# A change to a kernel

A Trainium2 kernel in raw Bass. Each change is traced through the code before it is run; then its result is given, and at the end why.

## The inputs

The reference program's inputs, by name, type and shape:

~~~text
x: float32 [16, 64, 512]
ctx_4096: float32 [16, 64, 512]
fside_Bx32xSxS2_0: float32 [16, 32, 64, 64]
mask_1x1xSxS2_ff0: float32 [1, 1, 64, 64]
mask_BxSxS2_bk0: bool [16, 64, 64]
L0_attn_w_qkv: float32 [512, 6144]
L0_attn_w_o: float32 [4096, 512]
L0_xattn_Wq: float32 [512, 512]
L0_xattn_Wk: float32 [512, 128]
L0_xattn_Wv: float32 [512, 128]
L0_xattn_Wo: float32 [512, 512]
L0_ffn_W_up: float32 [512, 512]
L0_ffn_gate_w: float32 [4, 512]
L0_ffn_expert_bias: float32 [4]
L0_ffn_lora_A: float32 [4, 8, 512]
L0_ffn_lora_B: float32 [4, 512, 8]
L1_attn_eta: float32 [1]
L1_xattn_Wq: float32 [512, 4096]
L1_xattn_Wk: float32 [512, 512]
L1_xattn_Wv: float32 [512, 512]
L1_xattn_Wo: float32 [4096, 512]
L1_ffn_W_base: float32 [512, 512]
L1_ffn_b_base: float32 [512]
L1_ffn_W_router: float32 [8, 512]
L1_ffn_A: float32 [8, 16, 512]
L1_ffn_B: float32 [8, 512, 16]
L2_attn_wq: float32 [512, 512]
L2_attn_bq: float32 [512]
L2_attn_wk: float32 [512, 128]
L2_attn_bk: float32 [128]
L2_attn_wv: float32 [512, 128]
L2_attn_bv: float32 [128]
L2_xattn_q_proj_w: float32 [4096, 512]
L2_xattn_k_proj_w: float32 [1024, 512]
L2_xattn_v_proj_w: float32 [1024, 512]
L2_xattn_o_proj_w: float32 [512, 4096]
L2_xattn_q_norm_w: float32 [128]
L2_xattn_k_norm_w: float32 [128]
L2_ffn_Wq: float32 [64, 512]
L2_ffn_Wr: float32 [48, 64]
L2_ffn_aux_keys: float32 [128, 64]
L2_ffn_aux_values: float32 [128, 512]
L2_ffn_Wvd: float32 [32, 512]
L2_ffn_Wvu: float32 [512, 32]
L2_ffn_Wu1: float32 [128, 512]
L2_ffn_bu1: float32 [128]
L2_ffn_Wu2: float32 [1, 128]
L2_ffn_bu2: float32 [1]
L2_ffn_gate_w1: float32 []
L2_ffn_gate_bias: float32 []
L2_ffn_log_rel: float32 [128]
L3_attn_Wqkv: float32 [512, 544]
L3_attn_Wo: float32 [512, 512]
L3_xattn_Wq: float32 [512, 4096]
L3_xattn_Wk: float32 [512, 4096]
L3_xattn_Wv: float32 [512, 4096]
L3_xattn_Wo: float32 [4096, 512]
L3_ffn_W_org: float32 [512, 512]
L3_ffn_lora_down: float32 [8, 512, 64]
L3_ffn_lora_up: float32 [8, 64, 512]
L3_ffn_lora_keys: float32 [8, 128]
L3_ffn_Wq: float32 [128, 512]
~~~

## The kernel

This version passes the check below. Parts that the changes do not touch are left out, as marked.

~~~python
from contextlib import ExitStack
import math
import numpy as np
import concourse.bass as bass
from concourse import mybir
F32 = mybir.dt.float32
F32R = mybir.dt.float32r
U8 = mybir.dt.uint8
ALU = mybir.AluOpType
ACT = mybir.ActivationFunctionType
AX = mybir.AxisListType
P = 128
BATCH, SEQ, DIM = 16, 64, 512
TOKENS = BATCH * SEQ
CH = DIM // P
TILES = TOKENS // P
HEADS = 32
HD = 128
# ... lines 19 to 25 left out
KV = 8
NR = HEADS // KV
# ... lines 28 to 36 left out
        self.sem, self.begin = sem, begin
    def at(self, n):
        return self.begin + n
class Signals:
    def __init__(self, nc, ctx):
# ... lines 42 to 49 left out
        self.q_done = released("q_done")
        self.k_done = released("k_done")
        self.v_done = released("v_done")
# ... lines 53 to 57 left out
        self.staged = released("staged")
        self.kd_done = released("kd_done")
# ... lines 60 to 75 left out
        self.k_ready = plain("k_ready")
        self.v_ready = plain("v_ready")
# ... lines 78 to 86 left out
        self.rope_step = plain("rope_step")
# ... lines 88 to 128 left out
class Steps:
    def __init__(self, signal, before=0):
        self.of, self.before, self.n = signal, before, 0
    def count(self):
        self.n += 1
        return self.of.sem
    def so_far(self):
        return self.of.at(self.before + self.n)
# ... lines 137 to 158 left out
def norm_vector(nc, dve, g):
    n, steps = g.norm, Steps(g.sig.norm_step)
# ... lines 161 to 180 left out
        bank = g.bank[t % 2]
# ... lines 182 to 194 left out
def wide_attention(nc, g, name, last, w_qo, w_kv, kv_heads, keys, scale, bias=None, mask=None,
                   q_norm=None, k_norm=None, key_mask=None):
    sig, feat, x, bank = g.sig, g.feat, g.x, g.bank
    both, rms = keys == "both", q_norm is not None
# ... lines 199 to 204 left out
    with ExitStack() as ctx:
# ... lines 206 to 276 left out
        with nc.Block() as block:
            @block.sync
            def _(sp):
# ... lines 280 to 303 left out
                with sp.Fori(0, rounds - 1) as i:
                    for n in range(2):
                        sp.wait_ge(sig.o_split.sem, sig.o_split.at(2 * i + n + 1))
                        load_q(2 * i + n + 1)
                        if both and n == 0:
                            sp.wait_ge(sig.k_done.sem, sig.k_done.at(UNITS * i + UNITS))
                            sp.wait_ge(sig.v_done.sem, sig.v_done.at(UNITS * i + UNITS))
# ... lines 311 to 352 left out
            def _(pe):
                def group_in(i, slot):
                    pe.wait_ge(landed(slot).sem, landed(slot).at(per_group * (i + 1)))
                def project_q(i, n):
                    uu, slot, u = BODY * i + n, n // UNITS, n % UNITS
                    if u == 0 and per_group and not rms:
                        group_in(i, slot)
                    for j in range(2):
                        if u == 0:
                            pe.wait_ge(sig.q_split.sem, sig.q_split.at(4 * i + 2 * slot + j + 1))
                        pe.wait_ge(sig.q_done.sem, sig.q_done.at(2 * uu - 1 + j))
                        for hh in range(2):
                            h = 2 * j + hh
                            for c in range(CH):
                                at = (h * CH + c) * HD
                                for n_part, (wp, fp) in enumerate(parts):
                                    mm = nc.tensor.matmul(
                                        bank[j][:, hh * UT:(hh + 1) * UT].rearrange("p (b s) -> p b s", b=UB),
                                        wqo[:, wp, at:at + HD], own[:, fp, c, UB * u:UB * u + UB, :],
                                        start=(c == 0 and n_part == 0), stop=(c == CH - 1 and n_part == 2))
                        mm.then_inc(sig.q_ready.sem, 1)
                def project_k(i, n):
                    slot, u = (0 if both else n // UNITS), n % UNITS
                    kr = k_round(i, n)
                    if both and n == 0:
                        pe.wait_ge(sig.kv_in.sem, sig.kv_in.at(16 * (i + 1)))
                    if rms:
                        pe.wait_ge(sig.keys_taken.sem, sig.keys_taken.at(kr))
                    else:
                        pe.wait_ge(sig.k_done.sem, sig.k_done.at(kbanks * kr))
                    if both or kbanks == 2:
                        pe.wait_ge(sig.v_done.sem, sig.v_done.at(kbanks * kr))
                    if rms:
                        if u == 0:
                            group_in(i, slot)
                        for tt in range(2):
                            for c in range(CH):
                                mm = nc.tensor.matmul(
                                    bank[2][:, tt * HD:(tt + 1) * HD],
                                    feat[:, keys, c, UB * u + 2 * tt:UB * u + 2 * tt + 2, :],
                                    wkv[:, slot, c * HD:(c + 1) * HD], start=(c == 0), stop=(c == CH - 1))
                        mm.then_inc(sig.k_ready.sem, 1)
                        return
                    for h in range(kv_heads):
                        for c in range(CH):
                            w = wkv[:, slot, c * kdim + h * HD:c * kdim + (h + 1) * HD]
                            if both:
                                mm = nc.tensor.matmul(bank[2][:, :].rearrange("p (b k s) -> p b k s", k=2, s=SEQ), w,
                                                      feat[:, :, c, UB * u:UB * u + UB, :].rearrange(
                                                          "p k b s -> p b k s"),
                                                      start=(c == 0), stop=(c == CH - 1))
                            else:
                                out = bank[2 + h // 2][:, (h % 2) * UT:(h % 2 + 1) * UT]
                                mm = nc.tensor.matmul(out.rearrange("p (b s) -> p b s", b=UB), w,
                                                      feat[:, keys, c, UB * u:UB * u + UB, :],
                                                      start=(c == 0), stop=(c == CH - 1))
                        if h % 2 == 1 or kv_heads == 1:
                            mm.then_inc(sig.k_ready.sem, 1)
                def project_v(i, n):
                    slot, u = (0 if both else n // UNITS), n % UNITS
                    kr = k_round(i, n)
                    off = CH * kdim
                    if both or kbanks == 2:
                        pe.wait_ge(sig.k_done.sem, sig.k_done.at(kbanks * (kr + 1)))
                    else:
                        pe.wait_ge(sig.v_done.sem, sig.v_done.at(kr))
                    if both:
                        for b in range(UB):
                            for c in range(CH):
                                for k in (CTX, SELF):
                                    mm = nc.tensor.matmul(
                                        value_bank[k * SEQ:(k + 1) * SEQ, b * HD:(b + 1) * HD],
                                        feat[:, k, c, UB * u + b, :], wkv[:, slot, off + c * HD:off + (c + 1) * HD],
                                        start=(c == 0), stop=(c == CH - 1))
                        mm.then_inc(sig.v_ready.sem, 1)
                        return
                    for tt in range(2):
                        for c in range(CH):
                            out = bank[2 + tt][:, :] if kbanks == 2 else bank[3][:, tt * HD:(tt + 1) * HD]
                            mm = nc.tensor.matmul(
                                out, feat[:, keys, c, UB * u + 2 * tt:UB * u + 2 * tt + 2, :],
                                wkv[:, slot, off + c * kdim:off + (c + 1) * kdim],
                                start=(c == 0), stop=(c == CH - 1))
                        if kbanks == 2 or tt == 1:
                            mm.then_inc(sig.v_ready.sem, 1)
# ... lines 438 to 453 left out
                def scores(i, n):
                    uu, u = BODY * i + n, n % UNITS
                    pe.wait_ge(sig.q_done.sem, sig.q_done.at(2 * uu + 2))
# ... lines 457 to 476 left out
                def turn_probs(i, n):
                    uu = BODY * i + n
                    for half in range(halves):
                        pe.wait_ge(sig.p_ready.sem, sig.p_ready.at(halves * uu + half + 1))
                        pe.wait_ge(sig.pt_done.sem, sig.pt_done.at(halves * uu + half))
                        for blk in range(4):
                            mm = nc.tensor.transpose(bank[5][:, blk * P:(blk + 1) * P],
                                                     probs[:, half, blk * P:(blk + 1) * P], g.ident[:])
                        mm.then_inc(sig.pt_ready.sem, 1)
                def weighted_values(i, n):
                    uu, u, par = BODY * i + n, n % UNITS, n % 2
                    pe.wait_ge(sig.pt_done.sem, sig.pt_done.at(halves * (uu + 1)))
                    if n < UNITS or not both:
                        pe.wait_ge(sig.v_done.sem, sig.v_done.at(kbanks * (k_round(i, n) + 1)))
                    pe.wait_ge(sig.added.sem, sig.added.at(2 * uu))
                    for b2 in range(2):
                        for bp in range(2):
                            out = bank[6 + b2]
                            if both:
                                mm = nc.tensor.matmul(out[:, bp * UT:(bp + 1) * UT], v[:, u, 2 * bp + b2, :],
                                                      p_t[:, bp, b2 * UT:(b2 + 1) * UT], start=True, stop=True)
                                continue
                            rows = slice(b2 * SEQ, (b2 + 1) * SEQ)
                            if kv_heads == 1:
                                mm = nc.tensor.matmul(out[:, bp * UT:(bp + 1) * UT], v[rows, par, bp, :],
                                                      p_t[rows, 0, bp * UT:(bp + 1) * UT], start=True, stop=True)
                                continue
                            for h in range(GH):
                                mm = nc.tensor.matmul(
                                    out[:, bp * UT + h * SEQ:bp * UT + (h + 1) * SEQ],
                                    v[rows, par, bp, h * HD:(h + 1) * HD],
                                    p_t[rows, 0, bp * UT + h * SEQ:bp * UT + (h + 1) * SEQ], start=True, stop=True)
                        mm.then_inc(sig.o_ready.sem, 1)
# ... lines 510 to 523 left out
                def step(front, back):
                    new_keys = front and (front[1] < UNITS or not both)
                    if front and rms:
                        project_k(*front)
                    if front:
                        project_q(*front)
                    if new_keys and not rms:
                        project_k(*front)
                    if back:
                        turn_probs(*back)
                    if new_keys:
                        project_v(*front)
                    if back:
                        weighted_values(*back)
# ... lines 538 to 548 left out
            def _(act):
                def queries(i, n):
                    uu = BODY * i + n
                    for j in range(2):
                        act.wait_ge(sig.q_ready.sem, sig.q_ready.at(2 * uu + j + 1))
                        if rms:
# ... lines 555 to 557 left out
                            nc.scalar.mul(q_t[:, 2 * j:2 * j + 2, :].rearrange("p h s -> p (h s)"),
                                          bank[j][:, :], q_w[:, 0:1]).then_inc(sig.q_done.sem, 1)
                        else:
                            nc.scalar.copy(q_t[:, 2 * j:2 * j + 2, :].rearrange("p h s -> p (h s)"),
                                           bank[j][:, :]).then_inc(sig.q_done.sem, 1)
                def keys_out(i, n):
                    kr = k_round(i, n)
                    if rms:
                        act.wait_ge(sig.k_ready.sem, sig.k_ready.at(kr + 1))
# ... lines 567 to 572 left out
                    for j in range(kbanks):
                        act.wait_ge(sig.k_ready.sem, sig.k_ready.at(kbanks * kr + j + 1))
# ... lines 575 to 636 left out
            def _(dve):
                head_steps = Steps(sig.dve_step)
# ... lines 639 to 662 left out
                def values(i, n):
                    kr = k_round(i, n)
                    for j in range(kbanks):
                        dve.wait_ge(sig.v_ready.sem, sig.v_ready.at(kbanks * kr + j + 1))
# ... lines 667 to 672 left out
                        nc.vector.tensor_copy(dst, src).then_inc(sig.v_done.sem, 1)
# ... lines 674 to 688 left out
                def softmax(i, n):
                    uu = BODY * i + n
                    for half in range(halves):
                        steps = Steps(sig.dve_step, head + per_unit * uu + before_exp * half)
# ... lines 693 to 738 left out
                    for half in range(halves):
                        steps = Steps(sig.dve_step, head + per_unit * uu + before_exp * halves + after_exp * half)
# ... lines 741 to 790 left out
def narrow_attention(nc, g, name, last, weights, keys, scale, bias=None, rope=None, out_proj=True):
    sig, feat, x, bank = g.sig, g.feat, g.x, g.bank
    nbody = 2
    rounds = TILES // nbody
    blocks = KV // 2
    wk_at, wv_at, wo_at = CH * DIM, CH * (DIM + P), CH * (DIM + 2 * P)
    vcols = 2 * (ND + 1)
    with ExitStack() as ctx:
# ... lines 799 to 801 left out
        ks = sb("ks", [P, 2, CH, P])
        q_t = sb("q_t", [P, 2, NR, P])
# ... lines 804 to 814 left out
        attn = sb("attn", [P, HEADS, ND])
        attn_t = sb("attn_t", [P, NR, P])
        if bias is not None:
            bias_sb = sb("bias", [P, NR, 512])
        if rope is not None:
            consts = sb("consts", [P, rope.shape[1]])
            rot = consts[:, 0:P]
            cos, sin = consts[:, P:P + SEQ], consts[:, P + SEQ:P + 2 * SEQ]
            at = P + 2 * SEQ
            q_bias, k_bias, v_bias = consts[:, at:at + NR], consts[:, at + NR:at + NR + 1], \
                consts[:, at + NR + 1:at + NR + 1 + P]
            turned_q = sb("turned_q", [P, NR * P])
            turned_k = sb("turned_k", [P, P])
        loads = 16 * (3 + (bias is not None) + (rope is not None))
        score_bank_free = sig.s_read if bias is not None else sig.shifted
        o_banks = (bank[3], bank[7])
        def o_block(r, jj):
            n = r * blocks + jj
            return (o_banks[0], n) if r < NR - 1 else (o_banks[1], n - (NR - 1) * blocks)
        def pipeline(engine, step):
            step(None, (0, 0), None)
            step((0, 0), (0, 1), None)
            with engine.Fori(0, rounds - 1) as i:
                step((i, 1), (i + 1, 0), (i, 0))
                step((i + 1, 0), (i + 1, 1), (i, 1))
            step((rounds - 1, 1), None, (rounds - 1, 0))
            step(None, None, (rounds - 1, 1))
        def own_batches(i, n):
            return bass.ds(2 * (nbody * i + n), 2)
        with nc.Block() as block:
            @block.sync
            def _(sp):
                sp.dma_start(head_of[:], g.t["head_of"]).then_inc(sig.small_in.sem, 16)
                sp.dma_start(half_of[:], g.t["half_of"]).then_inc(sig.small_in.sem, 16)
                if rope is not None:
                    sp.dma_start(consts[:], rope).then_inc(sig.small_in.sem, 16)
                sp.dma_start(w[:], weights).then_inc(sig.small_in.sem, 16)
                if bias is not None:
                    sp.dma_start(bias_sb[:].rearrange("p r c -> p (r c)"), bias).then_inc(sig.small_in.sem, 16)
                if last:
                    norm_sync(nc, sp, g)
            @block.gpsimd
            def _(pool):
# ... lines 858 to 880 stand in the diff
                    mm.then_inc(sig.k_ready.sem, 1)
                def project_q(i, n, chunks):
                    uu = nbody * i + n
                    if chunks[0] == 0:
                        if out_proj:
                            pe.wait_ge(sig.added.sem, sig.added.at(uu - 1))
                        if rope is not None:
                            pe.wait_ge(sig.kd_done.sem, sig.kd_done.at(uu))
                        pe.wait_ge(sig.q_done.sem, sig.q_done.at(uu))
                    for r in chunks:
                        for c in range(CH):
                            mm = nc.tensor.matmul(bank[0][:, r * P:(r + 1) * P].rearrange("p (b s) -> p b s", b=2),
                                                  w[:, c * DIM + r * P:c * DIM + (r + 1) * P],
                                                  feat[:, SELF, c, own_batches(i, n), :],
                                                  start=(c == 0), stop=(c == CH - 1))
                    if chunks[-1] == NR - 1:
                        mm.then_inc(sig.q_ready.sem, 1)
                def rotate(i, n):
                    uu = nbody * i + n
                    pe.wait_ge(sig.q_done.sem, sig.q_done.at(uu + 1))
                    nc.tensor.matmul(bank[1][:, :], rot, q_t[:, n % 2, :, :].rearrange("p r s -> p (r s)"),
                                     start=True, stop=True)
                    nc.tensor.matmul(bank[0][:, 0:P], rot, k_t[:], start=True, stop=True).then_inc(
                        sig.rotated.sem, 1)
                def scores(i, n, r):
                    uu = nbody * i + n
                    if r == 0:
                        pe.wait_ge(sig.kd_done.sem, sig.kd_done.at(uu + 1))
                        if rope is None:
                            pe.wait_ge(sig.q_done.sem, sig.q_done.at(uu + 1))
                    ss = NR * uu + r
                    pe.wait_ge(score_bank_free.sem, score_bank_free.at(ss - 1))
                    for b in range(2):
                        mm = nc.tensor.matmul(bank[4 + r % 2][b * SEQ:(b + 1) * SEQ, :],
                                              q_t[:, n % 2, r, b * SEQ:(b + 1) * SEQ],
                                              k_diag[:, n % 2, b, :, :].rearrange("p h k -> p (h k)"),
                                              start=True, stop=True)
                    mm.then_inc(sig.s_ready.sem, 1)
                def turn_probs(i, n, r):
                    ss = NR * (nbody * i + n) + r
                    pe.wait_ge(sig.exp_done.sem, sig.exp_done.at(ss + 1))
                    pe.wait_ge(sig.pt_done.sem, sig.pt_done.at(ss))
                    for jj in range(blocks):
                        mm = nc.tensor.transpose(bank[6][:, jj * P:(jj + 1) * P],
                                                 probs[:, r % 2, jj * P:(jj + 1) * P], g.ident[:])
                    mm.then_inc(sig.pt_ready.sem, 1)
                def weighted_values(i, n, r):
                    uu = nbody * i + n
                    ss = NR * uu + r
                    if r == 0:
                        pe.wait_ge(sig.v_done.sem, sig.v_done.at(uu + 1))
                        pe.wait_ge(sig.o_done.sem, sig.o_done.at(uu))
                    pe.wait_ge(sig.pt_done.sem, sig.pt_done.at(ss + 1))
                    for jj in range(blocks):
                        ob, at_block = o_block(r, jj)
                        for b in range(2):
                            mm = nc.tensor.matmul(
                                ob[b * SEQ:(b + 1) * SEQ, at_block * vcols:(at_block + 1) * vcols],
                                p_t[:, jj * P + b * SEQ:jj * P + (b + 1) * SEQ],
                                v_diag[:, n % 2, b, jj, :, :].rearrange("p h d -> p (h d)"),
                                start=True, stop=True)
                    if r == NR - 1:
                        mm.then_inc(sig.o_ready.sem, 1)
                def turn_output(i, n):
                    uu = nbody * i + n
                    pe.wait_ge(sig.o_done.sem, sig.o_done.at(uu + 1))
                    pe.wait_ge(sig.attn_taken.sem, sig.attn_taken.at(uu))
                    for r in range(NR):
                        mm = nc.tensor.transpose(bank[1][:, r * P:(r + 1) * P],
                                                 attn[:, r * KV:(r + 1) * KV, :].rearrange("p h d -> p (h d)"),
                                                 g.ident[:])
                    mm.then_inc(sig.attn_turned.sem, 1)
                def project_out(i, n, queries_too):
                    uu = nbody * i + n
                    pe.wait_ge(sig.attn_taken.sem, sig.attn_taken.at(uu + 1))
                    if queries_too:
                        pe.wait_ge(sig.q_done.sem, sig.q_done.at(uu + 2))
                    for r in range(NR):
                        mm = nc.tensor.matmul(bank[0][:, :], attn_t[:, r, :],
                                              w[:, wo_at + r * DIM:wo_at + (r + 1) * DIM],
                                              start=(r == 0), stop=(r == NR - 1))
                    mm.then_inc(sig.y_ready.sem, 1)
                pe.wait_ge(sig.small_in.sem, sig.small_in.at(loads))
                def step(unit, ahead, back):
                    late = rope is None
                    if unit:
                        scores(*unit, 0)
                        scores(*unit, 1)
# ... lines 969 to 975 stand in the diff
                        weighted_values(*unit, 0)
                    if back and out_proj:
                        project_out(*back, unit is not None)
                    if ahead and not late:
                        project_q(*ahead, range(NR))
                    if unit:
# ... lines 982 to 999 stand in the diff
            @block.scalar
            def _(act):
                def stage(i, n):
                    nc.scalar.copy(ks[:, n % 2, :, :].rearrange("p c (b s) -> p c b s", s=SEQ),
                                   feat[:, keys, :, own_batches(i, n), :]).then_inc(sig.staged.sem, 1)
                def queries(i, n):
                    uu = nbody * i + n
                    act.wait_ge(sig.q_ready.sem, sig.q_ready.at(uu + 1))
                    if rope is None:
                        nc.scalar.copy(q_t[:, n % 2, :, :].rearrange("p r s -> p (r s)"), bank[0][:, :]).then_inc(
                            sig.q_done.sem, 1)
                        return
                    for r in range(NR):
                        nc.scalar.activation(q_t[:, n % 2, r, :], bank[0][:, r * P:(r + 1) * P], ACT.Identity,
                                             bias=q_bias[:, r:r + 1])
                    nc.scalar.activation(k_t[:], bank[2][:, 0:P], ACT.Identity, bias=k_bias).then_inc(
                        sig.q_done.sem, 1)
                def exponentials(i, n, r):
                    ss = NR * (nbody * i + n) + r
                    act.wait_ge(sig.shifted.sem, sig.shifted.at(ss + 1))
                    nc.scalar.activation(probs[:, r % 2, :], shifted[:, r % 2, :], ACT.Exp,
                                         scale=1.0 if bias is not None else scale).then_inc(sig.exp_done.sem, 1)
                def turned(i, n, r):
                    ss = NR * (nbody * i + n) + r
                    act.wait_ge(sig.pt_ready.sem, sig.pt_ready.at(ss + 1))
                    nc.scalar.copy(p_t[:], bank[6][:, :]).then_inc(sig.pt_done.sem, 1)
                def output(i, n):
                    uu = nbody * i + n
                    act.wait_ge(sig.attn_turned.sem, sig.attn_turned.at(uu + 1))
                    nc.scalar.copy(attn_t[:].rearrange("p r s -> p (r s)"), bank[1][:, :]).then_inc(
                        sig.attn_taken.sem, 1)
                act.wait_ge(sig.small_in.sem, sig.small_in.at(loads))
                def step(unit, ahead, back):
                    if ahead:
                        stage(*ahead)
                    if unit:
                        exponentials(*unit, 0)
                    if back and out_proj:
                        output(*back)
                    if unit:
                        exponentials(*unit, 1)
                        turned(*unit, 0)
                        exponentials(*unit, 2)
                    if ahead and rope is not None:
                        queries(*ahead)
                    if unit:
                        turned(*unit, 1)
                        exponentials(*unit, 3)
                        turned(*unit, 2)
                        turned(*unit, 3)
                    if ahead and rope is None:
                        queries(*ahead)
                pipeline(act, step)
                if not last:
                    norm_scalar(nc, act, g)
            @block.vector
# ... lines 1056 to 1066 stand in the diff
                        dve.wait_ge(sig.rope_step.sem, steps.so_far())
                        vals = v_sum[:]
                    nc.vector.tensor_tensor(
                        v_diag[:, n % 2, :, :, :, 0:ND].rearrange("p b j h d -> p (b j) h d"),
                        vals.rearrange("p (bj h d) -> p bj h d", h=2, d=ND),
                        over(half_of[:], (1, 2 * blocks), (3, ND)), ALU.mult).then_inc(sig.v_done.sem, 1)
# ... lines 1073 to 1080 stand in the diff
                                                bank[1][:, :].rearrange("p (a s) -> p a s", s=SEQ),
                                                over(sin, (1, 2 * NR)), ALU.mult).then_inc(steps.count(), 1)
                        nc.vector.tensor_tensor(turned_k[:].rearrange("p (a s) -> p a s", s=SEQ),
                                                bank[0][:, 0:P].rearrange("p (a s) -> p a s", s=SEQ),
                                                over(sin, (1, 2)), ALU.mult).then_inc(steps.count(), 1)
                        q_rows = own_q.rearrange("p r (b s) -> p (r b) s", s=SEQ)
                        k_rows = k_t[:].rearrange("p (b s) -> p b s", s=SEQ)
                        nc.vector.tensor_tensor(q_rows, q_rows, over(cos, (1, 2 * NR)), ALU.mult).then_inc(
                            steps.count(), 1)
                        nc.vector.tensor_tensor(k_rows, k_rows, over(cos, (1, 2)), ALU.mult).then_inc(
                            steps.count(), 1)
                        dve.wait_ge(sig.rope_step.sem, steps.so_far())
                        q_flat = own_q.rearrange("p r s -> p (r s)")
                        nc.vector.tensor_tensor(q_flat, q_flat, turned_q[:], ALU.add).then_inc(steps.count(), 1)
                        nc.vector.tensor_tensor(k_t[:], k_t[:], turned_k[:], ALU.add).then_inc(steps.count(), 1)
                        dve.wait_ge(sig.rope_step.sem, steps.so_far())
                        key = k_t[:]
                    for b in range(2):
                        ins = nc.vector.tensor_tensor(k_diag[:, n % 2, b, :, :],
                                                      over(key[:, b * SEQ:(b + 1) * SEQ], (1, KV)),
                                                      over(head_of[:], (2, SEQ)), ALU.mult)
                    ins.then_inc(sig.kd_done.sem, 1)
                def softmax(i, n, r):
                    ss = NR * (nbody * i + n) + r
                    dve.wait_ge(sig.s_ready.sem, sig.s_ready.at(ss + 1))
                    raw = bank[4 + r % 2][:, :]
                    sh = shifted[:, r % 2, :]
                    m = mx[:, r % 2, :]
                    src = raw
                    if bias is not None:
                        nc.vector.scalar_tensor_tensor(sh, raw, scale, bias_sb[:, r, :], ALU.mult, ALU.add).then_inc(
                            sig.s_read.sem, 1)
                        dve.wait_ge(sig.s_read.sem, sig.s_read.at(ss + 1))
                        src = sh
                    rows = src.rearrange("p (h k) -> p h k", k=SEQ)
                    nc.vector.tensor_reduce(m, rows, AX.X, ALU.max).then_inc(sig.row_max.sem, 1)
                    dve.wait_ge(sig.row_max.sem, sig.row_max.at(ss + 1))
                    nc.vector.tensor_tensor(sh.rearrange("p (h k) -> p h k", k=SEQ), rows, over(m, (2, SEQ)),
                                            ALU.subtract).then_inc(sig.shifted.sem, 1)
                def normalise(i, n):
                    uu = nbody * i + n
                    steps = Steps(sig.row_sum, 2 * uu)
                    dve.wait_ge(sig.o_ready.sem, sig.o_ready.at(uu + 1))
                    first = (NR - 1) * KV
                    parts = [(o_banks[0][:, 0:first * (ND + 1)], 0, first),
                             (o_banks[1][:, 0:KV * (ND + 1)], first, HEADS)]
                    for ob, lo, hi in parts:
                        rows = ob.rearrange("p (h d) -> p h d", d=ND + 1)
                        nc.vector.reciprocal(recip[:, lo:hi], rows[:, :, ND]).then_inc(steps.count(), 1)
                    dve.wait_ge(sig.row_sum.sem, steps.so_far())
                    for ob, lo, hi in parts:
                        rows = ob.rearrange("p (h d) -> p h d", d=ND + 1)
                        ins = nc.vector.tensor_tensor(attn[:, lo:hi, :], rows[:, :, 0:ND],
                                                      over(recip[:, lo:hi], (2, ND)), ALU.mult)
                    ins.then_inc(sig.o_done.sem, 1)
                    if not out_proj:
                        dve.wait_ge(sig.o_done.sem, sig.o_done.at(uu + 1))
                        tile = x[:, bass.ds(uu, 1), :].rearrange("p t (k r d) -> p (t r) k d", k=KV, r=NR)
                        nc.vector.tensor_tensor(tile, tile, attn[:].rearrange("p (r k) d -> p r k d", r=NR),
                                                ALU.add).then_inc(sig.added.sem, 1)
                def add(i, n):
                    uu = nbody * i + n
                    dve.wait_ge(sig.y_ready.sem, sig.y_ready.at(uu + 1))
                    tile = x[:, bass.ds(uu, 1), :].rearrange("p t c -> p (t c)")
                    nc.vector.tensor_tensor(tile, tile, bank[0][:, :], ALU.add).then_inc(sig.added.sem, 1)
                head = Steps(sig.dve_step)
                dve.wait_ge(sig.small_in.sem, sig.small_in.at(loads))
                nc.vector.memset(v_diag[:], 0.0).then_inc(head.count(), 1)
                dve.wait_ge(sig.dve_step.sem, head.so_far())
                for par in range(2):
                    for h in range(2):
                        nc.vector.tensor_copy(v_diag[:, par, :, :, h, ND:ND + 1].rearrange("p b j d -> p (b j) d"),
                                              over(half_of[:, h:h + 1], (1, 2 * blocks))).then_inc(head.count(), 1)
                dve.wait_ge(sig.dve_step.sem, head.so_far())
                def step(unit, ahead, back):
                    if back:
                        normalise(*back)
                    if unit:
                        softmax(*unit, 0)
                        softmax(*unit, 1)
                    if ahead and rope is None:
                        spread_values(*ahead)
                        spread_keys(*ahead)
                    if unit:
# ... lines 1165 to 1176 stand in the diff
def routed_ffn(nc, g, name, last, weights, low, experts, rank, chosen, scaling, expert_bias=None, out_bias=None):
    sig, feat, x, bank = g.sig, g.feat, g.x, g.bank
    er = experts * rank
    cols = DIM + experts + er
    per_bank = 512 // er
    with ExitStack() as ctx:
        def sb(what, shape, dt=F32):
            return ctx.enter_context(nc.sbuf_tensor(f"{name}_{what}", shape, dt))
        w = sb("w", [P, CH, cols])
        up = sb("up", [er, DIM])
        before = sb("before", [P, experts, experts])
        logits = sb("logits", [P, TILES, experts])
        larger = sb("larger", [P, TILES, experts, experts])
        equal = sb("equal", [P, TILES, experts, experts])
        place = sb("place", [P, TILES, experts])
        weight = sb("weight", [P, TILES, experts])
        powers = sb("powers", [P, TILES, experts])
        top = sb("top", [P, TILES])
        z = sb("z", [P, 2, er])
        z_t = sb("z_t", [er, 2, P])
        if expert_bias is not None:
            e_bias = sb("e_bias", [P, experts])
        if out_bias is not None:
            o_bias = sb("o_bias", [P, DIM])
        loads = 16 * (3 + (expert_bias is not None) + (out_bias is not None))
        turn_banks = (bank[0], bank[7])
        with nc.Block() as block:
            @block.sync
            def _(sp):
                sp.dma_start(w[:].rearrange("p c n -> p (c n)"), weights).then_inc(sig.small_in.sem, 16)
                sp.dma_start(up[:], low).then_inc(sig.small_in.sem, 16)
                sp.dma_start(before[:].rearrange("p a b -> p (a b)"), g.t["before%d" % experts]).then_inc(
                    sig.small_in.sem, 16)
                if expert_bias is not None:
                    sp.dma_start(e_bias[:], expert_bias).then_inc(sig.small_in.sem, 16)
                if out_bias is not None:
                    sp.dma_start(o_bias[:], out_bias).then_inc(sig.small_in.sem, 16)
                if last:
                    norm_sync(nc, sp, g)
            @block.gpsimd
            def _(pool):
                if out_bias is not None:
# ... lines 1219 to 1270 left out
            def _(dve):
                steps = Steps(sig.dve_step)
# ... lines 1273 to 1332 left out
def unlike_attention(nc, g, name, last, eta):
    sig, feat, x, bank = g.sig, g.feat, g.x, g.bank
    per_bank = 512 // P
    with ExitStack() as ctx:
# ... lines 1337 to 1349 left out
        with nc.Block() as block:
# ... lines 1351 to 1398 left out
            def _(dve):
                steps = Steps(sig.dve_step)
# ... lines 1401 to 1431 left out
def memory_ffn(nc, g, name, last):
    sig, feat, x, bank = g.sig, g.feat, g.x, g.bank
# ... lines 1434 to 1437 left out
    with ExitStack() as ctx:
# ... lines 1439 to 1475 left out
        with nc.Block() as block:
# ... lines 1477 to 1499 left out
            def _(pe):
# ... lines 1501 to 1515 left out
                mm.then_inc(sig.k_ready.sem, 1)
                for n in range(2):
                    pe.wait_ge(sig.q_done.sem, sig.q_done.at(n + 1))
# ... lines 1519 to 1521 left out
                nc.tensor.matmul(bank[7][:, :], down[:], w_vu[:], start=True, stop=True).then_inc(
                    sig.v_ready.sem, 1)
# ... lines 1524 to 1542 left out
                for n in range(groups):
# ... lines 1544 to 1549 left out
                    for tt in range(four):
                        t = n * four + tt
                        if t == 0:
                            pe.wait_ge(sig.v_done.sem, sig.v_done.at(1))
# ... lines 1554 to 1560 left out
            def _(act):
                for n in range(2):
                    act.wait_ge(sig.q_ready.sem, n + 1)
                    nc.scalar.copy(q_t[:, n * 512:(n + 1) * 512], bank[n][0:BOTTLE, :]).then_inc(sig.q_done.sem, 1)
                act.wait_ge(sig.k_ready.sem, 1)
# ... lines 1566 to 1571 left out
                act.wait_ge(sig.v_ready.sem, 1)
                nc.scalar.copy(slot_values[:], bank[7][:, :]).then_inc(sig.v_done.sem, 1)
# ... lines 1574 to 1600 left out
            def _(dve):
                steps = Steps(sig.dve_step)
# ... lines 1603 to 1692 left out
def mixed_ffn(nc, g, name, last):
    sig, feat, x, bank = g.sig, g.feat, g.x, g.bank
# ... lines 1695 to 1697 left out
    with ExitStack() as ctx:
# ... lines 1699 to 1713 left out
        with nc.Block() as block:
# ... lines 1715 to 1725 left out
            def _(pe):
# ... lines 1727 to 1759 left out
                pe.wait_ge(sig.q_done.sem, sig.q_done.at(1))
# ... lines 1761 to 1783 left out
            def _(act):
                act.wait_ge(sig.q_ready.sem, 1)
                nc.scalar.mul(q_t[:], bank[7][:, 0:BATCH], 1.0 / SEQ).then_inc(sig.q_done.sem, 1)
# ... lines 1787 to 1792 left out
            def _(dve):
                steps = Steps(sig.dve_step)
# ... lines 1795 to 1832 left out
def build(nc, t, out):
    with ExitStack() as ctx:
# ... lines 1835 to 1841 left out
        g.bank = [ctx.enter_context(nc.psum_tensor(f"bank{n}", [P, 512], F32)) for n in range(8)]
        g.out_written = Signal(ctx.enter_context(nc.semaphore("out_written")), 0)
        loaded = ctx.enter_context(nc.semaphore("loaded"))
        g.sig = Signals(nc, ctx)
# ... lines 1846 to 1859 left out
        stages = [
# ... lines 1861 to 1869 left out
            lambda last: narrow_attention(nc, g, "l2a", last, t["l2a_w"], SELF, narrow, rope=t["l2a_consts"],
# ... lines 1871 to 1882 left out
def wide_inputs(arrays, name, wq, wk, wv, wo, kv_heads):
# ... lines 1884 to 1887 left out
    kv = [w.reshape(CH, P, n, kv_heads * HD).transpose(2, 1, 0, 3).reshape(n, P, -1) for w in (wk, wv)]
    arrays[name + "_kv"] = np.concatenate(kv, axis=2)
# ... lines 1890 to 1897 left out
def narrow_inputs(wq, wk, wv, wo):
    q = wq.reshape(CH, P, KV, NR, ND).transpose(1, 0, 3, 2, 4).reshape(P, -1)
    kv = [m.reshape(CH, P, P).transpose(1, 0, 2).reshape(P, -1) for m in (wk, wv)]
    parts = [q] + kv
    if wo is not None:
        parts.append(wo.reshape(KV, NR, ND, DIM).transpose(0, 2, 1, 3).reshape(P, -1))
    return np.concatenate(parts, axis=1)
def linear_bias():
# ... lines 1906 to 1909 left out
    b = b.reshape(KV, NR, SEQ, SEQ).transpose(2, 1, 0, 3).reshape(SEQ, -1)
# ... lines 1911 to 1947 left out
def lay_out(i):
# ... lines 1949 to 1975 left out
    bq = i["L2_attn_bq"].reshape(KV, NR, ND).transpose(0, 2, 1).reshape(P, NR)
# ... lines 1977 to 1995 left out
~~~

## The check

Each version is built for the chip and then run in the instruction-level simulator with its race detector on. The run must end, and the outputs must be finite and agree with the reference within bounds. A version can fail by a data race, a semaphore race, a deadlock, NaN or inf, wrong values, a read of memory that it has not written, or a refusal by the build. The simulator fills memory that was never written with NaN and refuses most reads of bytes that still belong to an earlier tile.

## Change 1, to the kernel above

~~~diff
--- before.py
+++ after.py
@@ -858,23 +858,28 @@
                 norm_pool(nc, pool, g)
             @block.tensor
             def _(pe):
-                def project_kv(i, n):
+                def project_v(i, n, b):
                     uu = nbody * i + n
-                    pe.wait_ge(sig.staged.sem, sig.staged.at(uu + 1))
-                    kv = bank[2]
+                    if b == 0:
+                        pe.wait_ge(sig.staged.sem, sig.staged.at(uu + 1))
+                        pe.wait_ge(sig.kd_done.sem, sig.kd_done.at(uu))
+                        pe.wait_ge(sig.v_done.sem, sig.v_done.at(uu))
+                        if rope is not None:
+                            pe.wait_ge(sig.q_done.sem, sig.q_done.at(uu + 1))
+                    for c in range(CH):
+                        for dup in range(2):
+                            mm = nc.tensor.matmul(
+                                bank[2][dup * SEQ:(dup + 1) * SEQ, (2 + b) * P:(3 + b) * P],
+                                ks[:, n % 2, c, b * SEQ:(b + 1) * SEQ],
+                                w[:, wv_at + c * P:wv_at + (c + 1) * P], start=(c == 0), stop=(c == CH - 1))
+                    if b == 1:
+                        mm.then_inc(sig.v_ready.sem, 1)
+                def project_k(i, n):
+                    uu = nbody * i + n
                     pe.wait_ge(sig.kd_done.sem, sig.kd_done.at(uu))
                     pe.wait_ge(sig.v_done.sem, sig.v_done.at(uu))
-                    if rope is not None:
-                        pe.wait_ge(sig.q_done.sem, sig.q_done.at(uu))
-                    for b in range(2):
-                        for c in range(CH):
-                            for dup in range(2):
-                                nc.tensor.matmul(
-                                    kv[dup * SEQ:(dup + 1) * SEQ, 2 * P + b * P:2 * P + (b + 1) * P],
-                                    ks[:, n % 2, c, b * SEQ:(b + 1) * SEQ],
-                                    w[:, wv_at + c * P:wv_at + (c + 1) * P], start=(c == 0), stop=(c == CH - 1))
                     for c in range(CH):
-                        mm = nc.tensor.matmul(kv[:, 0:P].rearrange("p (b s) -> p b s", b=2),
+                        mm = nc.tensor.matmul(bank[2][:, 0:P].rearrange("p (b s) -> p b s", b=2),
                                               w[:, wk_at + c * P:wk_at + (c + 1) * P],
                                               feat[:, keys, c, own_batches(i, n), :],
                                               start=(c == 0), stop=(c == CH - 1))
@@ -969,7 +974,10 @@
                     if back and out_proj:
                         turn_output(*back)
                     if ahead:
-                        project_kv(*ahead)
+                        if late:
+                            project_v(*ahead, 0)
+                            project_v(*ahead, 1)
+                        project_k(*ahead)
                     if unit:
                         turn_probs(*unit, 0)
                         scores(*unit, 2)
@@ -982,18 +990,17 @@
                         turn_probs(*unit, 1)
                         scores(*unit, 3)
                         weighted_values(*unit, 1)
-                        turn_probs(*unit, 2)
-                    if ahead and late:
-                        project_q(*ahead, range(NR // 2))
                     if ahead and not late:
                         rotate(*ahead)
-                    if unit:
-                        weighted_values(*unit, 2)
-                        turn_probs(*unit, 3)
-                    if ahead and late:
-                        project_q(*ahead, range(NR // 2, NR))
-                    if unit:
-                        weighted_values(*unit, 3)
+                    for r in (2, 3):
+                        if unit:
+                            turn_probs(*unit, r)
+                        if ahead and late:
+                            project_q(*ahead, range((r - 2) * NR // 2, (r - 1) * NR // 2))
+                        if ahead and not late:
+                            project_v(*ahead, r - 2)
+                        if unit:
+                            weighted_values(*unit, r)
                 pipeline(pe, step)
                 if not last:
                     norm_tensor(nc, pe, g)
@@ -1056,11 +1063,12 @@
             def _(dve):
                 def spread_values(i, n):
                     uu = nbody * i + n
-                    dve.wait_ge(sig.k_ready.sem, sig.k_ready.at(uu + 1))
+                    dve.wait_ge(sig.v_ready.sem, sig.v_ready.at(uu + 1))
+                    if rope is None:
+                        dve.wait_ge(sig.k_ready.sem, sig.k_ready.at(uu + 1))
                     vals = bank[2][:, 2 * P:4 * P]
                     if rope is not None:
-                        steps = Steps(sig.rope_step, 7 * uu)
-                        dve.wait_ge(sig.q_done.sem, sig.q_done.at(uu + 1))
+                        steps = Steps(sig.rope_step, 7 * uu + 6)
                         nc.vector.tensor_tensor(v_sum[:].rearrange("p (b c) -> p b c", b=2),
                                                 vals.rearrange("p (b c) -> p b c", b=2), over(v_bias, (1, 2)),
                                                 ALU.add).then_inc(steps.count(), 1)
@@ -1073,8 +1081,9 @@
                 def spread_keys(i, n):
                     uu = nbody * i + n
                     key = bank[2][:, 0:P]
+                    dve.wait_ge(sig.k_ready.sem, sig.k_ready.at(uu + 1))
                     if rope is not None:
-                        steps = Steps(sig.rope_step, 7 * uu + 1)
+                        steps = Steps(sig.rope_step, 7 * uu)
                         own_q = q_t[:, n % 2, :, :]
                         dve.wait_ge(sig.rotated.sem, sig.rotated.at(uu + 1))
                         nc.vector.tensor_tensor(turned_q[:].rearrange("p (a s) -> p a s", s=SEQ),
@@ -1165,12 +1174,11 @@
                         softmax(*unit, 2)
                     if back and out_proj:
                         add(*back)
-                    if ahead and rope is not None:
-                        spread_values(*ahead)
                     if unit:
                         softmax(*unit, 3)
                     if ahead and rope is not None:
                         spread_keys(*ahead)
+                        spread_values(*ahead)
                 pipeline(dve, step)
                 dve.wait_ge(sig.added.sem, sig.added.at(TILES))
                 norm_vector(nc, dve, g)
~~~

### Trace

1. The diff, in order.
- PE: `project_kv` splits into `project_v(i, n, b)`, which writes `bank[2]` columns 256:384 or 384:512, and `project_k`, which writes columns 0:128. Semaphores: `staged`, `kd_done`, `v_done`, `q_done`, `v_ready`, `k_ready`.
- PE `step`, head: `late` (no rope) runs V0, V1, K; rope runs K only.
- PE `step`, tail: `rotate` moves ahead of `turn_probs(2)`; a loop over `r` in (2, 3) holds the halves of `project_q` (late) or `project_v(r - 2)` (rope).
- DVE `spread_values`: waits on `v_ready`, and without rope also on `k_ready`; the `q_done` wait goes; the `rope_step` base becomes `7 * uu + 6`.
- DVE `spread_keys`: waits on `k_ready`; base `7 * uu`.
- DVE `step`: with rope, values follow keys after `softmax(3)`.

2. Is the late path changed in substance? Order on PE is still V0, V1, K. The slices `(2 + b) * P:(3 + b) * P` are 256:384 and 384:512, the same as `2 * P + b * P`. For r=2 the range is 0 to 1*4//2 = 2; for r=3 it is 2 to 4. The tail is turn 2, q half, values 2, turn 3, q half, values 3, as before. DVE waits on both `v_ready` and `k_ready` before reading `bank[2]`, so K's matmuls cannot be writing the bank during the V read. Nothing moves here.

3. Accumulation bits in `bank[2]`, rope. K runs as four matmuls over all partitions with `start=(c == 0)` and is complete before V. V b=0 opens groups in partitions 0:64 and 64:128, separate quadrants, and its eight matmuls end before b=1 begins. Can the `start` of V b=0 or b=1 damage what is already there? The Trainium skill's PSUM page states that `first_mm` clears bits and not data, over the bank and the written quadrants. K and V b=0 are closed groups by then, so their data stands. Between b=0 and b=1 stand `weighted_values(2)` (banks 3 or 7) and `turn_probs(3)` (bank 6), none in bank 2. The late order is likewise three closed phases.

4. PE writing V against ACT reading K. ACT `queries` reads `bank[2][:, 0:P]` after `q_ready.at(uu + 1)`. PE issues `project_k` before `project_q`, and the TensorE page has matmuls complete in program order, so `q_ready` covers K. V could collide with that read, being in the same bank. `project_v` with b == 0 waits for `q_done.at(uu + 1)`, whose increment sits on the `k_t` activation that reads the bank. Closed by that line.

5. PE writing K of unit A against readers of unit A-1. The old `q_done.at(uu)` wait is gone from K. DVE's `v_sum` read is covered by `v_done.at(uu)`, since the `v_diag` product follows a wait on `rope_step`. ACT's K read of A-1 is covered because PE itself passed `q_done.at(uu)` in `rotate` and `project_v` of A-1. `spread_keys` with rope reads banks 0, 1 and `k_t`; its `key = bank[2]...` is only a name, replaced later.

6. DVE `spread_values` dropped `q_done`. It waits `v_ready.at(uu + 1)`, carried by the last matmul of b=1, dup=1. That matmul comes after `q_done(uu + 1)` was passed on PE, so ACT and DVE do not meet in bank 2. PE's next writer of the bank is `project_k(A+1)`, held by `v_done.at(A + 1)`.

7. `rope_step` counts. Unit 0: keys counts 4, waits 4; counts 2, waits 6. Values start at base 6, count 1, wait 7. Unit 1: keys base 7, waits 11 and 13; values 14. Unit 7: base 49, ends at 56. The order keys then values holds in the first step too (`step(None, (0, 0), None)`), so each base equals the increments already made.

8. The staging buffer `ks`, slot A%2. ACT `stage(A)` overwrites what `project_v(A-2)` read, and V now sits later in its step. Before `stage(A)`, ACT has finished `turned(A-2, 3)`, which waits on `pt_ready` from `turn_probs(A-2, 3)`. That transpose is one PE step after `project_v(A-2)`. For A=2: `turned(unit 0, 3)` precedes it, and `project_v(0)` was in the prologue. In the prologue ACT may raise `staged` to 2 before PE waits for 1, because `queries(0)` no longer follows that wait. The increments come from one in-order engine, the wait is a threshold, and `stage(1)` writes slot 1. Harmless.

9. Deadlock, rope, middle trip with unit A-1, ahead A, back A-2. PE: scores 0, 1; turn_output (if `out_proj`); K(A); turn 0; scores 2; values 0; out (if `out_proj`); q(A); turn 1; scores 3; values 1; rotate; turn 2; V0; values 2; turn 3; V1; values 3. ACT: stage(A), exp 0, output (if `out_proj`), exp 1, turned 0, exp 2, queries(A), turned 1, exp 3, turned 2, turned 3. `weighted_values(1)` needs `turned 1`, which follows `queries(A)`, so `rotate`'s earlier place meets a `q_done` already set. DVE: normalise, softmax 0, 1, 2, add (if `out_proj`), softmax 3, keys(A), values(A). Softmax 3 needs scores 3, already issued; keys need rotate; values need V1, which needs `exp 3` and `turned 2` only. No PE instruction in this step waits on values(A); `project_k(A+1)` does in the next. The prologue is K, q, rotate, V0, V1 with `q_done(1)` set by ACT after q. The last steps have `ahead` None and skip all this.

10. Rotate's banks. It writes bank 1, whose earlier `attn` transposes were read by ACT before `attn_taken`, waited for in `project_out` when `out_proj` holds. It writes `bank[0][:, 0:P]` after `q_done`. Both sets of readers from A-1 finished before `kd_done`.

11. `v_diag` and `v_sum`. `v_diag[A%2]` was last read by `weighted_values(A-2)`; DVE passed `o_ready` for A-2 in `normalise(back)` at the step's head. Reads of the new `v_diag` wait on `v_done.at(uu + 1)`. `v_sum` has a wait between write and read, and its next write follows `v_ready`, which PE raises only after its wait on `v_done` of the unit before.

12. The name `v_ready` is new to this function. It is `plain`, like `k_ready`; `memory_ffn` compares it with literal 1 after wide layers use it, so printed code treats it as starting anew per layer. The resetting lines are left out. Counts within the layer: one increment per unit, waited as `uu + 1`.

13. Weighing. No fault stands. The riskiest new access is V's write into bank 2 beside ACT's K read, closed by `pe.wait_ge(sig.q_done.sem, sig.q_done.at(uu + 1))`. The remaining doubt is the unseen semaphore reset. The forecast is a pass.

Verdict before the run: it passes the check (chance of passing: 93 in 100).

### Result

The version passed the check.

## Why change 1 passed

A near version failed with a data race:

~~~text
PsumBankConflict: PSUM bank conflict (core 0): DVE READ(bank2) and the earlier PE WRITE(bank2) both use PSUM bank 2, partitions 0-31, and nothing orders them: the earlier instruction is PE instruction #3508 and engine DVE is only synchronized with PE instructions through #3504.
Prior Instruction I-3421 :  PE Matmult out=[dt.float32@bank2_set:[[512, 128], [1, 128]]] in=[dt.float32@feat_set+3072:[[8192, 128], [1, 128]], dt.float32@l0x_w_set+2432:[[5120, 128], [1, 128]]] start_tensor_calc=False stop_tensor_calc=True tile_size=(128, 128) tile_position=(0, 0)  update:S[k_ready]++1
[cut]
~~~

From that version to this one:

~~~diff
--- before.py
+++ after.py
@@ -1065,7 +1065,9 @@
                     uu = nbody * i + n
                     dve.wait_ge(sig.v_ready.sem, sig.v_ready.at(uu + 1))
+                    if rope is None:
+                        dve.wait_ge(sig.k_ready.sem, sig.k_ready.at(uu + 1))
                     vals = bank[2][:, 2 * P:4 * P]
                     if rope is not None:
-                        steps = Steps(sig.rope_step, 7 * uu)
+                        steps = Steps(sig.rope_step, 7 * uu + 6)
                         nc.vector.tensor_tensor(v_sum[:].rearrange("p (b c) -> p b c", b=2),
                                                 vals.rearrange("p (b c) -> p b c", b=2), over(v_bias, (1, 2)),
@@ -1082,5 +1084,5 @@
                     dve.wait_ge(sig.k_ready.sem, sig.k_ready.at(uu + 1))
                     if rope is not None:
-                        steps = Steps(sig.rope_step, 7 * uu + 1)
+                        steps = Steps(sig.rope_step, 7 * uu)
                         own_q = q_t[:, n % 2, :, :]
                         dve.wait_ge(sig.rotated.sem, sig.rotated.at(uu + 1))
~~~

The easiest place to break is the path without rope. There PE issues `project_v(*ahead, 0)`, `project_v(*ahead, 1)`, then `project_k(*ahead)`, all into `bank[2]`. The new `v_ready` rises with the last V matmul, while the four K matmuls into columns 0:128 still follow. DVE then reads columns 256:512 of the same bank.

The columns are disjoint, yet the message names one bank and partitions 0-31 as a conflict. The Trainium skill's PSUM page gives the same rule: engines collide per bank and quadrant, whatever the address.

This version keeps `if rope is None:` with `dve.wait_ge(sig.k_ready.sem, sig.k_ready.at(uu + 1))` before the read. The near version lacked that line. Its message shows the result: DVE is synchronized through PE #3504, and the unordered write is #3508, which carries `update:S[k_ready]++1` and reads `l0x_w`. The gap of four equals the K matmuls, so #3504 is likely the last V matmul. The `k_ready` wait in `spread_keys` comes too late, since values run first there.

With rope, K is issued before V, so `v_ready` already covers K's writes. ACT's read of K is kept from V by `pe.wait_ge(sig.q_done.sem, sig.q_done.at(uu + 1))`.

On a chip. No chip run of this version is shown, and a pass in the simulator leaves that open.

The trace in hindsight. Step 2 decided it: both `v_ready` and `k_ready` are awaited before the V read, which is what the near version lacked. Step 13 ranks the rope path's ACT read as riskiest, a different pair, closed correctly in step 4.

Step 3 is false in "banks 3 or 7": `weighted_values(*unit, 2)` has r=2 < NR-1=3, so it writes `bank[3]` alone; the argument about bank 2 stands. Step 9 is false in "`exp 3` and `turned 2` only": V1 also stands behind V0's waits on `staged`, `kd_done`, `v_done` and `q_done`; all are met, so there is no hang.

Step 12 rested on the left-out semaphore reset; the simulator pass settles that doubt, and the early `staged` count of step 8, for the check.

To carry over. When one semaphore for a shared PSUM bank is split in two, check for each issue order that the reader's wait covers the last write into the bank, even in columns it does not read, or that each later write waits for the read.
